# A change to a kernel

A Trainium2 kernel in raw Bass. Each change is traced through the code before it is run; then its result is given, and at the end why.

## The inputs

From the reference program:

~~~python
kernel_name = 'mk_decoder_postln_d2_seqx_r2_1117a1'
~~~

The reference program's inputs, by name, type and shape:

~~~text
x: float32 [8, 100, 512]
ctx_1024: float32 [8, 722, 512]
mask_BxS2_ik0: int32 [8, 722]
L0_attn_lmlg: float32 [512]
L0_attn_theta: float32 [512]
L0_attn_last_conv_init: float32 [512]
L0_xattn_Wq: float32 [512, 512]
L0_xattn_bq: float32 [512]
L0_xattn_Wk: float32 [512, 512]
L0_xattn_bk: float32 [512]
L0_xattn_Wv: float32 [512, 512]
L0_xattn_bv: float32 [512]
L0_xattn_Wo: float32 [512, 512]
L0_xattn_bo: float32 [512]
L0_ffn_U1: float32 [512, 128]
L0_ffn_V1: float32 [128, 2048]
L0_ffn_b1: float32 [2048]
L0_ffn_U2: float32 [2048, 128]
L0_ffn_V2: float32 [128, 512]
L0_ffn_b2: float32 [512]
L1_attn_Wq: float32 [512, 512]
L1_attn_Wk: float32 [512, 512]
L1_attn_Wv: float32 [512, 512]
L1_attn_Wo: float32 [512, 512]
L1_attn_gn_weight: float32 [512]
L1_attn_gn_bias: float32 [512]
L1_xattn_Wq: float32 [512, 512]
L1_xattn_Wkv: float32 [512, 1024]
L1_xattn_Wproj: float32 [512, 512]
L1_xattn_bproj: float32 [512]
L1_ffn_w1_w: float32 [2048, 512]
L1_ffn_w1_s: float32 [2048]
L1_ffn_w2_w: float32 [2048, 512]
L1_ffn_w2_s: float32 [2048]
L1_ffn_h1_w: float32 [2048, 2048]
L1_ffn_h1_s: float32 [2048]
L1_ffn_h2_w: float32 [2048, 2048]
L1_ffn_h2_s: float32 [2048]
L1_ffn_w3_w: float32 [512, 2048]
L1_ffn_w3_s: float32 [512]
~~~

## The kernel

This version passes the check below. Parts that the changes do not touch are left out, as marked.

~~~python
import concourse.bass as bass
from concourse import mybir
from contextlib import ExitStack
from collections import namedtuple
NB, T, D = 8, 100, 512
KEYS = 722
H, HD = 16, 32
P = 128
C = D // P
TOK = NB * T
HALF = TOK // 2
G = H // C
# ... lines 13 to 17 left out
KA = 512
# ... lines 19 to 25 left out
STACK = 3 * HD
# ... lines 27 to 50 left out
PAIRS = H // 2
# ... lines 52 to 60 left out
def decoder_kernel(nc, d):
    fp32, f32r, i32 = mybir.dt.float32, mybir.dt.float32r, mybir.dt.int32
    ACT, ALU, AX = mybir.ActivationFunctionType, mybir.AluOpType, mybir.AxisListType
    top = [-(-nc.sbuf_base // 64) * 64]
    LIMIT = nc.sbuf_usable_end
    def at(name, shape, dt):
        n = 4
        for x in shape[1:]:
            n *= x
        t = nc.alloc_sbuf_tensor_at(name, shape, dt, offset=top[0])
        top[0] += -(-n // 32) * 32
        assert top[0] <= LIMIT, (name, top[0], LIMIT)
        return t
# ... lines 74 to 76 left out
    with ctx:
# ... lines 78 to 90 left out
        mhalf = at("mhalf", [P, H], fp32)
# ... lines 92 to 94 left out
        resid = at("resid", [T, 2, D], fp32)
        rows = at("rows", [T, D], fp32)
        phase_at = top[0]
        wkv_at = top[0]
        wk, wv = pair("wk", [P, C, D]), pair("wv", [P, C, D])
        wqo_at = top[0]
        wqo = pair("wqo", [P, C, D])
        craw_at = top[0]
        ctx_raw = at("ctx_raw", [P, 2, KEYS], fp32)
# ... lines 104 to 109 stand in the diff
        conv_at = top[0]
        top[0] = kT_at
        ctx_more = at("ctx_more", [P, 2, KEYS], fp32)
        top[0] = conv_at
        kS = at("kS", [P, 2, G, KEYS], f32r)
# ... lines 115 to 121 stand in the diff
        mask_raw, maskb = at("mask_raw", [NB, KEYS], i32), at("maskb", [NB, KEYS], fp32)
        top[0] = raw_at + 4 * BLK
        rinv, lows = at("rinv", [P, C, T], fp32), at("lows", [P, C, T], fp32)
        top[0] = y_at + 4 * D
        oT_hi = at("oT_hi", [P, C, T], f32r)
        top[0] = resid_at + 4 * D
        oT = Pair(oT_hi, at("oT_lo", [P, C, T], f32r))
        top[0] = shared_end
# ... lines 130 to 133 left out
        top[0] = conv_at
# ... lines 135 to 139 left out
        top[0] = shared_end
        acc = at("acc", [P, C, TOK], fp32)
        top[0] = wkv_at
        v1, u2 = pair("v1", [P, FF]), pair("u2", [P, M, RANK])
        assert top[0] <= wqo_at
        top[0] = cT_at
# ... lines 146 to 148 left out
        top[0] = vv_at
        f_act, f_g = at("f_act", [P, 4, HALF], fp32), pair("f_g", [P, 4, HALF])
        assert top[0] <= kT_at
        top[0] = wkv_at
# ... lines 153 to 155 left out
        top[0] = wqo_at
# ... lines 157 to 161 left out
        top[0] = cT_at
# ... lines 163 to 166 left out
        top[0] = vv_at
# ... lines 168 to 173 left out
        top[0] = kT_at
        rk, rv = pair("rk", [P, C, D]), pair("rv", [P, C, D])
        cosx, sinx = at("cosx", [P, 2, HALF], fp32), at("sinx", [P, 2, HALF], fp32)
        top[0] = shared_end
# ... lines 178 to 182 left out
        k_dram = nc.dram_tensor("k_parts", (2, P, 2, KEYS), fp32, kind="Internal").ap()
        mask_dram = nc.dram_tensor("mask_bias", (NB, KEYS), fp32, kind="Internal").ap()
        def ps(name, n):
            return ctx.enter_context(nc.psum_tensor(name, [P, n], fp32))
        psS = [ps("psS0", 2 * KA), ps("psS1", 2 * KA)]
        psT = ps("psT", 2 * KA)
        psO = ps("psO", KA)
        psJ = ps("psJ", KA)
# ... lines 191 to 196 stand in the diff
        st_view = [t[:, :].rearrange("p (i n) -> p i n", i=2)[:, :, 0:HK * T] for t in st_bank]
        bank4b = [psT[:, 0:KA], psT[:, KA:2 * KA], psO[:, :], psJ[:, :]]
        consts_in, conv_in, x_in, small_ready = sem("consts_in"), sem("conv_in"), sem("x_in"), sem("small_ready")
# ... lines 200 to 202 left out
        ln_in, ln_y, ln_stat, ln_mv = sem("ln_in"), sem("ln_y"), sem("ln_stat"), sem("ln_mv")
        ln_eps, ln_rstd, ln_x = sem("ln_eps"), sem("ln_rstd"), sem("ln_x")
        tx_mm, tx_hi, tx_lo = sem("tx_mm"), sem("tx_hi"), sem("tx_lo")
        conv_done = sem("conv_done")
        out_done = sem("out_done")
# ... lines 208 to 216 stand in the diff
                         "v_lo s_mm decayed p_hi p_lo pv_mm g_sum g_mean g_dev g_sq g_sum2 g_eps g_root g_norm to_mm "
                         "o_affine o_hi o_lo")
        E = sems("ffn1_", "blk_used w_mm silu gated g_hi g_lo m_mm act conv_hi conv_lo")
        rows_in, apart = sem("rows_in"), sem("apart")
        def wait(eng, s, v):
            if isinstance(v, int) and v <= 0:
                return
            eng.wait_ge(s, v)
        def wait_apart(eng, s, v):
            wait(eng, s, v)
            if not isinstance(v, int):
                eng.sem_inc(apart, 1)
        def block_parts(name, i, w):
# ... lines 230 to 232 left out
            src = raw[:, n % 2, 0:wide]
            if len(w.hi.shape) == 2:
                sl = slice(wide * i, wide * (i + 1))
                return w.hi[:, sl], w.lo[:, sl], src
            k = wide // w.hi.shape[-1]
            sl = slice(k * i, k * (i + 1))
            return w.hi[:, sl, :], w.lo[:, sl, :], src.rearrange("p (a b) -> p a b", a=k)
# ... lines 240 to 245 stand in the diff
            nc.tensor.matmul(out, st[0], mv_[1], start=False, stop=False)
            return nc.tensor.matmul(out, st[1], mv_[0], start=False, stop=last)
        def col(name, c):
# ... lines 249 to 253 left out
        def _(sp):
            def blocks(name, k0, k):
                for i in range(k0, k0 + k):
# ... lines 257 to 267 stand in the diff
            def keys_out(L, b, g, i):
                k0, kn = HALVES[i]
# ... lines 270 to 288 stand in the diff
                    sp.wait_ge(A.q_lo, 2 * C * L + u + 1)
                    sp.dma_start(q_dram[:, :, m, h * HALF:(h + 1) * HALF].rearrange("x p t -> p x t"),
                                 qst[:, u % 2, :, :].bitcast(fp32)).then_inc((A.q_out0, A.q_out1)[h], 16)
            def queries_in(L, b, g):
                wait_apart(sp, A.st_mm, H * (b + NB * L) + G * (g + 1) - H)
                for r, x in enumerate((0, 0, 1)):
                    sp.dma_start(qS[HD * r:HD * (r + 1), G * g:G * (g + 1), :].bitcast(fp32),
                                 q_dram[x, :, g, bass.ds(b * T, T)].rearrange("(j p) t -> p j t", j=G))\
                      .then_inc((A.qs_in0, A.qs_in1, A.qs_in2, A.qs_in3)[g], 16)
# ... lines 298 to 333 stand in the diff
                with nc.sync.Fori(0, NB - 1) as b:
                    batch(b, False)
                batch(NB - 1, True)
            def row(n, k):
                sp.dma_start(rows[:, :], d[n][:, :].broadcast_to([T, D])).then_inc(rows_in, 16)
# ... lines 339 to 347 stand in the diff
            sp.dma_start(mask_raw[:, :], d["mask"]).then_inc(A.mask_in, 16)
            blocks("wv0", 0, 2)
            blocks("wq0", 0, 2)
            sp.wait_ge(A.mask_done, 1)
            sp.dma_start(mask_dram[:, :], maskb[:, :]).then_inc(A.mask_out, 16)
            keys_out(0, 0, 0, 0)
            keys_out(0, 0, 0, 1)
# ... lines 355 to 357 left out
            sp.wait_ge(A.o_scaled, NB)
            for n, k in (("u1", 1), ("v1", 2), ("u2", 2), ("v2", 1), ("rq", 2)):
                blocks(n, 0, k)
            sp.wait_ge(A.resid_done, NB)
# ... lines 362 to 365 left out
            sp.wait_ge(F.acc_mm, 2 * M)
            for t, n in ((ctab, "cos"), (stab, "sin"), (rotm, "rotm"), (decay, "decay")):
# ... lines 368 to 374 stand in the diff
            for n in ("wk1", "wv1", "wq1"):
                blocks(n, 0, 2)
            keys_out(1, 0, 0, 0)
            keys_out(1, 0, 0, 1)
# ... lines 379 to 381 left out
            sp.wait_ge(A.o_scaled, 2 * NB)
            with nc.sync.Fori(0, FFN_PAIRS) as i:
                for e in range(2):
                    sp.wait_ge(w_split, 2 * i + (BLOCKS["w12"] + e - 1))
                    sp.dma_start(raw[:, e, :], d["ffn"][bass.ds(2 * i + e, 1)].rearrange("a p n -> (a p) n"))\
                      .then_inc(raw_in[e], 16)
            for b in range(NB):
                sp.wait_ge(ln_x, LN_LAST + b + 1)
# ... lines 390 to 392 left out
        def _(pool):
            def split_lo(name, i, w):
                n = BLOCKS[name] + i
                hi, lo, src = block_parts(name, i, w)
                pool.wait_ge(w_hi, n + 1)
# ... lines 398 to 405 stand in the diff
                nc.gpsimd.tensor_tensor(pT[:, h % 4, :, T:2 * T], p[:, h % 2, :].rearrange("p (k t) -> p k t", k=NKC),
                                        pT[:, h % 4, :, 0:T], ALU.subtract).then_inc(A.pt_lo, 1)
            def low_values(L, b):
                B = b + NB * L
                wait_apart(pool, A.u_done, PAIRS * B + PAIRS)
                wait_apart(pool, A.pt_lo, H * B + H)
                for j in range(G):
                    r = HD * (1 + j % 2)
                    wait_apart(pool, A.x_done, G * B + j)
                    nc.gpsimd.tensor_copy(lows[HD * j:HD * (j + 1), :, :], heads_sum[r:r + HD, j:H:G, :])                      .then_inc(A.x_done, 1)
                wait_apart(pool, A.x_done, G * B + G)
            def pads(n):
                nc.gpsimd.memset(vv[:, :, :, 2 * HD:3 * HD].bitcast(fp32), 1.0).then_inc(A.pads, 1)
                pool.wait_ge(A.pads, n + 1)
                nc.gpsimd.memset(kS[STACK:TROWS, :, :, :].bitcast(fp32), 1.0).then_inc(A.pads, 1)
                nc.gpsimd.memset(qS[STACK:TROWS, :, :].bitcast(fp32), 1.0).then_inc(A.pads, 1)
                pool.wait_ge(A.pads, n + 3)
            def root(n, s):
                wait_apart(pool, ln_mv, n + 1)
                nc.gpsimd.tensor_scalar(veps[:, s, :], mv[:, s, 1:2], EPS, None, ALU.add).then_inc(ln_eps, 1)
                wait_apart(pool, ln_eps, n + 1)
                nc.gpsimd.tensor_tensor(rstd[:, s, :], veps[:, s, :], mhalf[0:T, 0:1], ALU.pow).then_inc(ln_rstd, 1)
            def add_bias(L, b, s, n, done):
                wait_apart(pool, ln_y, n - (0 if s is None else 1))
                s = s or 0
                nc.gpsimd.tensor_tensor(resid[:, s, :], x_res[:, b, :], rows[:, :], ALU.add).then_inc(done, 1)
            def attention(L, base):
                def batch(b, last, first=False):
# ... lines 434 to 442 stand in the diff
                    low_values(L, b)
                pool.wait_ge(rows_in, 16 + 32 * L)
                batch(0, False, first=True)
# ... lines 446 to 448 left out
                root(base + NB - 1, 0)
# ... lines 450 to 453 left out
            nc.gpsimd.memset(nmx[:, :, :], 1.0).then_inc(A.pads, 1)
# ... lines 455 to 458 left out
            pool.wait_ge(A.mask_in, 16)
            nc.gpsimd.tensor_scalar(maskb[:, :], mask_raw[:, :], 0.0, MASKED, ALU.is_equal, ALU.mult)\
              .then_inc(A.mask_done, 1)
# ... lines 462 to 471 left out
            nc.gpsimd.memset(kS[STACK:STACK + 1, :, :, :].bitcast(fp32), 0.0).then_inc(A.pads, 1)
# ... lines 473 to 487 left out
            def rope_sum(u):
# ... lines 489 to 491 left out
                nc.gpsimd.tensor_tensor(qk[u // (2 * C)][:, m, h * HALF:(h + 1) * HALF], cosx[:, u % 2, :],
                                        sinx[:, u % 2, :], ALU.add).then_inc(R.rope, 1)
# ... lines 494 to 538 left out
            pool.wait_ge(ln_in, LN_RET + NB)
# ... lines 540 to 555 left out
        def _(act):
            def transposed_hi(n, b):
                act.wait_ge(tx_mm, n + 1)
                nc.scalar.activation(xT.hi[:, :, b * T:(b + 1) * T],
                                     tx_bank[n % 4][:, 0:C * T].rearrange("p (c t) -> p c t", c=C), ACT.Copy)\
                  .then_inc(tx_hi, 1)
            def weights_hi(name, i, w):
                n = BLOCKS[name] + i
                hi, _, src = block_parts(name, i, w)
# ... lines 565 to 581 stand in the diff
                    act.wait_ge(A.q_mm, n + 1)
                    if u >= 2:
                        act.wait_ge((A.q_out0, A.q_out1)[u % 2], 16 * (n // 2))
                    dst, src = qst[:, u % 2, 0, :], bank4[u % 4][:, 0:HALF]
                    if L == 0:
                        nc.scalar.activation(dst, src, ACT.Identity, bias=col("bq", u // 2)).then_inc(A.q_hi, 1)
                    else:
                        nc.scalar.activation(dst, src, ACT.Copy).then_inc(A.q_hi, 1)
            def keys_hi(L, b, g, i):
                n = 8 * (b + NB * L) + 2 * g + i
                k0, kn = HALVES[i]
                act.wait_ge(A.k_mm, n + 1)
                wait(act, (A.kd_out0, A.kd_out1)[i], 16 * (C * (b + NB * L) + g))
                dst = kst[:, i, 0, 0:kn]
                if L == 0:
                    nc.scalar.activation(dst, psJ[:, 0:kn], ACT.Identity, bias=col("bk", g)).then_inc(A.k_hi, 1)
                else:
                    nc.scalar.activation(dst, psJ[:, 0:kn], ACT.Copy).then_inc(A.k_hi, 1)
            def values_hi(L, b, j):
                B = b + NB * L
                act.wait_ge(A.v_mm, NKC * B + j + 1)
                if j == 0:
                    wait(act, A.pv_mm, PAIRS * B)
                n = key_rows(j)
                nc.scalar.activation(values_at(vv, n, j, 0),
                                     v_bank[j][0:n, 0:D].rearrange("p (r e c) -> p r e c", e=2, c=HD), ACT.Copy)\
                  .then_inc(A.v_hi, 1)
            def attention(L):
                def probs(b, h):
                    B, e = b + NB * L, h % 2
                    act.wait_ge(A.st_mm, H * B + h + 1)
                    wait(act, A.pt_lo, H * B + h - 1)
                    nc.scalar.activation(p[:, e, :].rearrange("p (i n) -> p i n", i=2), st_view[e], ACT.Exp,
                                         scale=SCALE).then_inc(A.exped, 1)
                def probs_hi(b, h):
                    B, e = b + NB * L, h % 2
                    if e == 0:
                        wait(act, A.pv_mm, PAIRS * B + h // 2 - 1)
                    nc.scalar.activation(pT[:, h % 4, :, 0:T].rearrange("p (i k) t -> p i k t", i=2),
                                         st_view[e].rearrange("p i (k t) -> p i k t", k=HK), ACT.Exp, scale=SCALE)\
                      .then_inc(A.pt_hi, 1)
                def max_rows(b, t):
                    act.wait_ge(A.t_mm, PAIRS * (b + NB * L) + t + 1)
# ... lines 625 to 634 stand in the diff
                    cp.then_inc(A.z_done, 1)
                def batch(b, last):
                    for t in range(PAIRS):
# ... lines 638 to 651 left out
                        else:
                            if t < PAIRS - 1:
                                max_rows(b, t + 1)
                            probs(b, 2 * t + 1)
                            probs_hi(b, 2 * t + 1)
                    if not last:
# ... lines 658 to 664 stand in the diff
                        keys_hi(L, b + 1, 2, 0)
                    act.wait_ge(A.o_biased if L == 0 else A.o_scaled, b + 1 + (NB if L else 0))
                    nc.scalar.activation(oT.hi[:, :, :], oraw[:, :, :], ACT.Copy).then_inc(A.o_hi, 1)
# ... lines 668 to 695 left out
            for b in range(NB):
                act.wait_ge(ln_in, LN_CONV + b + 1)
                wait(act, ln_x, LN_CONV + b - 1)
                nc.scalar.activation(y[:, b % 2, :], ln_bank[b % 2][0:T, :], ACT.Copy).then_inc(ln_y, 1)
# ... lines 700 to 713 left out
            act.wait_ge(ln_in, LN_ATT0 + NB)
# ... lines 715 to 724 left out
            for u in range(2 * M):
                act.wait_ge(F.h_mm, u + 1)
                wait(act, F.h_lo, u - 3)
# ... lines 728 to 737 left out
            for u in range(R_UNITS):
                m, h = u // 2 % C, u % 2
                act.wait_ge(R.q_mm, u + 1)
                nc.scalar.activation(qk[u // (2 * C)][:, m, h * HALF:(h + 1) * HALF], bank4[u % 4][:, 0:HALF],
                                     ACT.Copy).then_inc(R.q_raw, 1)
            def operands_hi(b):
                ts = bass.ds(b * T, T)
                wait_apart(act, R.v_mm, b)
                nc.scalar.activation(xb.hi[:, :, :], xT.hi[:, :, ts], ACT.Copy)
                nc.scalar.activation(xb.lo[:, :, :], xT.lo[:, :, ts], ACT.Copy).then_inc(R.x_ready, 1)
# ... lines 748 to 752 left out
                nc.scalar.activation(kb.hi[:, :, :], qk[1][:, :, ts], ACT.Copy).then_inc(R.kb_hi, 1)
            def probs_hi(b, g):
                act.wait_ge(R.decayed, C * b + g + 1)
                wait(act, R.pv_mm, C * b + g - 1)
                nc.scalar.activation(pb.hi[:, g % 2, :], p_raw[:, g % 2, :], ACT.Copy).then_inc(R.p_hi, 1)
            def ffn_hi(i, e):
                act.wait_ge(raw_in[e], 16 * i + 16 * (BLOCKS["w12"] // 2 + 1))
                nc.scalar.activation(fw.hi[:, e, :], raw[:, e, :], ACT.Copy).then_inc(w_hi, 1)
            def retention_values_hi(b):
                act.wait_ge(R.v_mm, b + 1)
                wait(act, R.pv_mm, C * b)
                nc.scalar.activation(vb.hi[:, :], psT[0:T, 0:D], ACT.Copy).then_inc(R.v_hi, 1)
# ... lines 765 to 837 left out
            for stage, (name, steps, func) in enumerate((("h1s", M, ACT.Gelu), ("h2s", M, ACT.Gelu),
                                                         ("w3s", C, ACT.Copy))):
                if stage:
                    act.wait_ge(E.m_mm, 2 * M * stage)
                    act.wait_ge(E.act, 2 * M * stage)
                    for k in range(M):
                        nc.scalar.activation(hid.hi[:, k, :], h_act[:, k, :], ACT.Copy).then_inc(E.conv_hi, 1)
# ... lines 845 to 865 left out
        def _(dve):
# ... lines 867 to 871 left out
            def norm_stats(n, s, src):
                nc.vector.bn_stats(stats[:, s, :], src).then_inc(ln_stat, 1)
                wait_apart(dve, ln_stat, n + 1)
                nc.vector.bn_aggr(mv[:, s, :], stats[:, s, :]).then_inc(ln_mv, 1)
            def norm_apply(n, s, src, b):
                dve.wait_ge(ln_rstd, n + 1)
                nc.vector.tensor_scalar(x_res[:, b, :], src,
                                        mv[:, s, 0:1], rstd[:, s, :], ALU.subtract, ALU.mult).then_inc(ln_x, 1)
            def transposed_lo(n, b):
                dve.wait_ge(tx_hi, n + 1)
                sl = slice(b * T, (b + 1) * T)
                nc.vector.tensor_tensor(xT.lo[:, :, sl],
                                        tx_bank[n % 4][:, 0:C * T].rearrange("p (c t) -> p c t", c=C),
                                        xT.hi[:, :, sl], ALU.subtract).then_inc(tx_lo, 1)
            def keys_lo(L, b, g, i):
                kn = HALVES[i][1]
                dve.wait_ge(A.k_hi, 8 * (b + NB * L) + 2 * g + i + 1)
                hi, lo = kst[:, i, 0, 0:kn], kst[:, i, 1, 0:kn]
                if L == 0:
                    nc.vector.scalar_tensor_tensor(lo, psJ[:, 0:kn], col("bk", g), hi, ALU.add, ALU.subtract)\
                      .then_inc(A.k_lo, 1)
                else:
                    nc.vector.tensor_tensor(lo, psJ[:, 0:kn], hi, ALU.subtract).then_inc(A.k_lo, 1)
            def queries_lo(L):
                for u in range(2 * C):
                    dve.wait_ge(A.q_hi, 2 * C * L + u + 1)
                    hi, lo, src = qst[:, u % 2, 0, :], qst[:, u % 2, 1, :], bank4[u % 4][:, 0:HALF]
                    if L == 0:
                        nc.vector.scalar_tensor_tensor(lo, src, col("bq", u // 2), hi, ALU.add, ALU.subtract)\
                          .then_inc(A.q_lo, 1)
                    else:
                        nc.vector.tensor_tensor(lo, src, hi, ALU.subtract).then_inc(A.q_lo, 1)
            def values_lo(L, b, j):
                dve.wait_ge(A.v_hi, NKC * (b + NB * L) + j + 1)
                n = key_rows(j)
                nc.vector.tensor_tensor(values_at(vv, n, j, 1),
                                        v_bank[j][0:n, 0:D].rearrange("p (r e c) -> p r e c", e=2, c=HD),
# ... lines 909 to 916 stand in the diff
                    wait_apart(dve, A.s_mm, H * (b + NB * L) + h + 1)
                    nc.vector.tensor_reduce(nraw[:, h % 2:h % 2 + 1], psS[0][0:T, 0:KEYS], AX.X, ALU.max, negate=True)\
                      .then_inc(A.maxed, 1)
# ... lines 920 to 939 stand in the diff
                    dve.wait_ge(A.x_done, G * B + G)
                    nc.vector.tensor_tensor(oraw[:, :, :], oraw[:, :, :], lows[:, :, :], ALU.add).then_inc(A.o_sum, 1)
                    dve.wait_ge(A.o_sum, B + 1)
                    dve.wait_ge(A.r_done, B + 1)
                    nc.vector.tensor_tensor(oraw[:, :, :], oraw[:, :, :], rinv[:, :, :], ALU.mult).then_inc(A.o_scaled, 1)
                    if L == 0:
                        dve.wait_ge(A.o_scaled, B + 1)
# ... lines 947 to 952 stand in the diff
                        if t >= 2:
# ... lines 954 to 959 stand in the diff
                            keys_lo(L, b, *KEYS_AT[t])
                        if t in NEXT_KEYS_AT and not last:
# ... lines 962 to 968 stand in the diff
                    heads_out(b, PAIRS - 2)
                    heads_out(b, PAIRS - 1)
# ... lines 971 to 984 left out
                    dve.wait_ge(A.o_hi, B + 1)
                    nc.vector.tensor_tensor(oT.lo[:, :, :], oraw[:, :, :], oT.hi[:, :, :], ALU.subtract)\
                      .then_inc(A.o_lo, 1)
# ... lines 988 to 998 stand in the diff
                max_parts(0, 0)
                batch(0, False, first=True)
# ... lines 1001 to 1006 stand in the diff
            MAGIC = 1.5 * 2.0 ** 23
            def reduce_angle(x, n):
                chain(nc.vector.tensor_scalar(n, x, 1.0 / 6.283185307179586, MAGIC, ALU.mult, ALU.add))
                chain(nc.vector.tensor_scalar(n, n, -MAGIC, None, ALU.add))
                for part in TWO_PI:
                    chain(nc.vector.scalar_tensor_tensor(x, n, -part, x, ALU.mult, ALU.add))
# ... lines 1013 to 1016 left out
            chain(nc.vector.tensor_tensor(dec[:, :, :], kvec[:, :, :],
                                          e1[:, :].unsqueeze(2).to_broadcast([P, C, TAPS]), ALU.mult))
            assert link[0] == CH_DEC
            chain(nc.vector.tensor_tensor(ang[:, :, :], kvec[:, :, :],
                                          th[:, :].unsqueeze(2).to_broadcast([P, C, TAPS]), ALU.mult))
# ... lines 1022 to 1036 left out
            for k in range(1, NB):
                for c in range(C):
                    dve.wait_ge(conv_done, C * (k - 1) + c + 1)
                    nc.vector.scalar_tensor_tensor(acc[:, c, k * T:TOK], cin[:, c, 0:TOK - k * T], taps[:, c, k:k + 1],
                                                   acc[:, c, k * T:TOK], ALU.mult, ALU.add).then_inc(conv_done, 1)
# ... lines 1042 to 1051 left out
            for b in range(NB):
                dve.wait_ge(ln_y, LN_CONV + b + 1)
# ... lines 1054 to 1065 left out
            def norm(n, b, s, src, other):
                dve.wait_ge(ln_in, n + 1)
                dve.wait_ge(ln_x, n - 1 if s is not None else n)
                s = s or 0
                nc.vector.tensor_tensor(y[:, s, :], src, other, ALU.add).then_inc(ln_y, 1)
                dve.wait_ge(ln_y, n + 1)
# ... lines 1072 to 1089 left out
            for u in range(2 * M):
                dve.wait_ge(F.h_act, u + 1)
                wait(dve, F.acc_mm, u - 3)
# ... lines 1093 to 1104 left out
            for u in range(R_UNITS):
                dve.wait_ge(R.rot_mm, u + 1)
                wait(dve, R.rope, u - 1)
# ... lines 1108 to 1124 left out
            def retention_dve(b, cur=True, prev=True, before=True, after=True):
# ... lines 1126 to 1169 left out
                if cur:
                    dve.wait_ge(R.pv_mm, C * b + C)
                    nc.vector.tensor_reduce(gsum[:, :], heads(psO[0:T, 0:D]), AX.X, ALU.add).then_inc(R.g_sum, 1)
                    dve.wait_ge(R.g_sum, b + 1)
                    nc.vector.tensor_scalar(gneg[:, :], gsum[:, :], -1.0 / HD, None, ALU.mult).then_inc(R.g_mean, 1)
# ... lines 1175 to 1187 left out
            dve.wait_ge(ln_in, LN_RET + NB)
# ... lines 1189 to 1210 left out
            def gate_parts(i, q):
# ... lines 1212 to 1215 left out
                nc.vector.tensor_tensor(hid.lo[sl], gated[:, q % 2, :], hid.hi[sl], ALU.subtract).then_inc(E.g_lo, 1)
# ... lines 1217 to 1229 left out
        def _(pe):
            def keys(L, b, g, i, weights=None):
                B = b + NB * L
                k0, kn = HALVES[i]
                wait(pe, A.k_lo, 8 * B + 2 * g + i)
                if g == 0 and i == 0 and not weights:
                    pe.wait_ge(A.ctx_even, 2 * B + 2)
                    pe.wait_ge(A.ctx_odd, 2 * B + 2)
                for c in range(C):
                    if weights:
                        pe.wait_ge(w_split, BLOCKS[weights] + c // 2 + 1)
                        pe.wait_ge((A.ctx_even, A.ctx_odd)[c % 2], 2 * B + c // 2 + 1)
# ... lines 1242 to 1244 left out
                mm.then_inc(A.k_mm, 1)
            def values(L, b, j):
                B = b + NB * L
                if j < 2:
                    wait(pe, A.pt_hi, H * B - 1)
                elif j < 4:
                    wait(pe, A.pt_hi, H * B)
                else:
                    pe.wait_ge(A.v_lo, NKC * B + j - 3)
# ... lines 1254 to 1257 left out
                mm.then_inc(A.v_mm, 1)
            def transpose_x(n, b):
                pe.wait_ge(ln_x, n + 1)
                wait(pe, tx_lo, n - 3)
# ... lines 1262 to 1265 left out
            def queries(L, w):
                for u in range(2 * C):
                    m, h = u // 2, u % 2
                    wait(pe, A.q_lo, 2 * C * L + u - 3)
# ... lines 1270 to 1272 left out
                                   (xT.hi[:, c, tk], xT.lo[:, c, tk]), c == 0, c == C - 1)
                    mm.then_inc(A.q_mm, 1)
            def attention(L, base):
# ... lines 1276 to 1284 stand in the diff
                        if k0 and h % 2 == 0:
                            wait(pe, A.rows_set, PAIRS * B + h // 2)
                        mm = nc.tensor.matmul(psS[0][0:T, k0:k0 + kn], qS[0:SROWS, h, :],
                                              kS[0:SROWS, g % 2, j, k0:k0 + kn], start=True, stop=True)
                    mm.then_inc(A.s_mm, 1)
                def max_turned(b, t):
                    pe.wait_ge(A.nm, PAIRS * (b + NB * L) + t + 1)
                    for e in range(2):
                        mm = nc.tensor.transpose(psS[0][0:3, KEYS + e * T:KEYS + (e + 1) * T], nmx[:, e, :],
                                                 ident[0:T, 0:T])
                    mm.then_inc(A.t_mm, 1)
                def scores_turned(b, h):
                    B = b + NB * L
                    g, j = divmod(h, G)
                    if h % 2 == 0:
                        pe.wait_ge(A.rows_set, PAIRS * B + h // 2 + 1)
                    if h < 2:
                        pe.wait_ge(A.v_lo, NKC * (B + 1))
                    wait(pe, A.pt_hi, H * B + h - 1)
# ... lines 1304 to 1308 left out
                    mm.then_inc(A.st_mm, 1)
                def weighted(b, h):
                    B, t, e = b + NB * L, h // 2, h % 2
                    pe.wait_ge(A.pt_lo, H * B + h + 1)
                    if e == 0:
                        wait(pe, A.u_done, PAIRS * B + t)
                    if h == 0:
                        wait(pe, ln_y, base + b)
# ... lines 1317 to 1322 left out
                def batch(b, last):
# ... lines 1324 to 1360 left out
                    pe.wait_ge(A.o_lo, b + 1 + (NB if L else 0))
                    pe.wait_ge(A.u_done, PAIRS * (b + NB * L) + PAIRS)
# ... lines 1363 to 1365 left out
                    mm.then_inc(ln_in, 1)
# ... lines 1367 to 1382 left out
            for b in range(NB):
                if b == 0:
                    pe.wait_ge(conv_done, C * (NB + 1))
                wait(pe, ln_y, LN_CONV + b - 1)
# ... lines 1387 to 1647 left out
~~~

## The check

Each version is built for the chip and then run in the instruction-level simulator with its race detector on. The run must end, and the outputs must be finite and agree with the reference within bounds. A version can fail by a data race, a semaphore race, a deadlock, NaN or inf, wrong values, a read of memory that it has not written, or a refusal by the build. The simulator fills memory that was never written with NaN and refuses most reads of bytes that still belong to an earlier tile.

## Change 1, to the kernel above

~~~diff
--- before.py
+++ after.py
@@ -104,6 +104,9 @@
         cT_at = top[0]
         cT = pair("cT", [P, C, KEYS])
         vv_at = top[0]
+        top[0] = cT_at + 4 * (C + 2) * KEYS
+        ctx_late = at("ctx_late", [P, 2, KEYS], fp32)
+        top[0] = vv_at
         vv = at("vv", [P, NKC, H // 2, VB], f32r)
         kT_at = top[0]
         kst = at("kst", [P, 2, 2, KH], f32r)
@@ -115,7 +118,7 @@
         qS = at("qS", [P, H, T], f32r)
         u_at = top[0]
         heads_sum = at("heads_sum", [STACK, H, T], fp32)
-        nraw, nmx = at("nraw", [T, 2], fp32), at("nmx", [T, 2, 3], fp32)
+        nmx = at("nmx", [T, 2, 3], fp32)
         top[0] = u_at
         qst = at("qst", [P, 2, 2, HALF], f32r)
         top[0] = u_at
@@ -191,6 +194,7 @@
         ln_bank = [psO[:, :], psJ[:, :]]
         bank4 = [t[:, i:i + KA] for i in (0, KA) for t in psS]
         tx_bank = bank4
+        nraw = psS[0][0:T, KEYS + 2 * T:KEYS + 2 * T + 2]
         st_bank = [psS[1], psT]
         v_bank = [psS[1][:, 0:KA], psS[1][:, KA:2 * KA], psT[:, 0:KA], psT[:, KA:2 * KA], psS[1][:, 0:KA],
                   psS[1][:, KA:2 * KA]]
@@ -208,9 +212,9 @@
         ffn0_resid = sem("ffn0_resid")
         def sems(prefix, names):
             return namedtuple("Sems", names)(*[sem(prefix + n) for n in names.split()])
-        A = sems("att_", "ctx_in0 ctx_in1 more_in ctx_hi ctx_even ctx_odd k_mm k_hi k_lo kd_out0 kd_out1 ks_in0 ks_in1 v_mm v_hi v_lo "
+        A = sems("att_", "ctx_in0 ctx_in1 more_in ctx_hi ctx_even ctx_odd k_mm k_hi k_lo kd_out0 kd_out1 ks_in0 ks_in1 ks_in2 ks_in3 v_mm v_hi v_lo "
                          "q_mm q_hi q_lo q_out0 q_out1 qs_in0 qs_in1 qs_in2 qs_in3 s_mm maxed nm_hi nm t_mm rows_set st_mm exped pt_hi pt_lo pv_mm "
-                         "u_done r_done z_done x_done o_sum o_scaled o_biased o_hi o_lo resid_done mask_in mask_done "
+                         "u_done sums r_done z_done x_done o_sum o_scaled o_biased o_hi o_lo resid_done mask_in mask_done "
                          "mask_out pads")
         F = sems("ffn0_", "p_mm p_hi p_lo h_mm h_act h_hi h_lo acc_mm q_hi q_lo")
         R = sems("ret_", "tables_in q_mm q_raw rot_mm cos sin rope zero kb_hi k_ready x_ready q_hi q_ready v_mm v_hi "
@@ -240,6 +244,10 @@
         def values_at(t, n, j, part):
             v = t[0:n, j].rearrange("p r (x c) -> p r x c", x=5)
             return v[:, :, part:part + 4:3, :]
+        def context_part(b, c):
+            if c < 2:
+                return ctx_raw[:, c, :]
+            return ctx_more[:, c - 2, :] if isinstance(b, int) and b == 0 else ctx_late[:, c - 2, :]
         FFN0_W = {"u1": u1, "v1": v1, "u2": u2, "v2": v2}
         def three(out, st, mv_, first, last, n=None):
             nc.tensor.matmul(out, st[0], mv_[0], start=first, stop=False)
@@ -257,11 +265,16 @@
                     n = BLOCKS[name] + i
                     wait(sp, w_split, n - 1)
                     sp.dma_start(raw[:, n % 2, :], d[name][i]).then_inc(raw_in[n % 2], 16)
-            def context(L, b, cs):
-                for c in cs:
-                    wait_apart(sp, (A.ctx_even, A.ctx_odd)[c % 2], 2 * (NB * L + b) + c // 2)
-                    sp.dma_start(ctx_raw[:, c % 2, :], d["ctxT"][c, :, bass.ds(b * KEYS, KEYS)])\
-                      .then_inc((A.ctx_in0, A.ctx_in1)[c % 2], 16)
+            def context(L, b):
+                for c in range(2):
+                    wait_apart(sp, (A.ctx_even, A.ctx_odd)[c], 2 * (NB * L + b))
+                    sp.dma_start(ctx_raw[:, c, :], d["ctxT"][c, :, bass.ds(b * KEYS, KEYS)])\
+                      .then_inc((A.ctx_in0, A.ctx_in1)[c], 16)
+            def context_rest(L, b):
+                wait_apart(sp, A.k_mm, 2 * C * (NB * L + b))
+                for c in range(2, C):
+                    sp.dma_start(ctx_late[:, c - 2, :], d["ctxT"][c, :, bass.ds(b * KEYS, KEYS)])\
+                      .then_inc(A.more_in, 16)
             def context_more():
                 for c in range(2, C):
                     sp.dma_start(ctx_more[:, c % 2, :], d["ctxT"][c, :, 0:KEYS]).then_inc(A.more_in, 16)
@@ -270,19 +283,20 @@
                 wait_apart(sp, A.k_lo, 8 * (NB * L + b) + (2 * g + i + 1))
                 sp.dma_start(k_dram[g % 2, :, :, k0:k0 + kn], kst[:, i, :, 0:kn].bitcast(fp32))\
                   .then_inc((A.kd_out0, A.kd_out1)[i], 16)
-            def keys_in(L, b, g):
-                B = b + NB * L
+            def keys_in(L, b, t):
+                B, g, j = b + NB * L, t // 2, 2 * (t % 2)
                 wait_apart(sp, A.kd_out0, 16 * C * B + 16 * (g + 1))
                 wait_apart(sp, A.kd_out1, 16 * C * B + 16 * (g + 1))
-                wait_apart(sp, A.st_mm, H * B + G * (g - 1))
+                wait_apart(sp, A.st_mm, H * B + 2 * t - 6)
+                ks_in = (A.ks_in0, A.ks_in1, A.ks_in2, A.ks_in3)[t % 4]
                 for r, x in enumerate((0, 1, 0)):
-                    sp.dma_start(kS[HD * r:HD * (r + 1), g % 2, :, :].bitcast(fp32),
-                                 k_dram[g % 2, :, x, :].rearrange("(j p) n -> p j n", j=G))\
-                      .then_inc((A.ks_in0, A.ks_in1)[g % 2], 16)
+                    sp.dma_start(kS[HD * r:HD * (r + 1), g % 2, j:j + 2, :].bitcast(fp32),
+                                 k_dram[g % 2, HD * j:HD * (j + 2), x, :].rearrange("(j p) n -> p j n", j=2))\
+                      .then_inc(ks_in, 16)
                 if L == 1:
-                    sp.dma_start(kS[STACK:STACK + 1, g % 2, :, :].bitcast(fp32),
-                                 mask_dram[bass.ds(b, 1), :].unsqueeze(1).to_broadcast([1, G, KEYS]))\
-                      .then_inc((A.ks_in0, A.ks_in1)[g % 2], 16)
+                    sp.dma_start(kS[STACK:STACK + 1, g % 2, j:j + 2, :].bitcast(fp32),
+                                 mask_dram[bass.ds(b, 1), :].unsqueeze(1).to_broadcast([1, 2, KEYS]))\
+                      .then_inc(ks_in, 16)
             def queries_out(L):
                 for u in range(2 * C):
                     m, h = u // 2, u % 2
@@ -298,36 +312,43 @@
             def attention_loads(L):
                 def batch(b, last):
                     if not last:
-                        context(L, b + 1, (0, 1))
+                        context(L, b + 1)
                     keys_out(L, b, 2, 1)
-                    keys_in(L, b, 2)
+                    keys_in(L, b, 4)
+                    keys_out(L, b, 3, 0)
+                    keys_in(L, b, 5)
                     if not last:
                         queries_in(L, b + 1, 0)
-                    keys_out(L, b, 3, 0)
                     keys_out(L, b, 3, 1)
                     if not last:
-                        context(L, b + 1, (2, 3))
-                    keys_in(L, b, 3)
+                        context_rest(L, b + 1)
+                    keys_in(L, b, 6)
+                    keys_in(L, b, 7)
                     if not last:
                         queries_in(L, b + 1, 1)
                         queries_in(L, b + 1, 2)
                         keys_out(L, b + 1, 0, 0)
                         keys_out(L, b + 1, 0, 1)
                         keys_in(L, b + 1, 0)
+                        keys_in(L, b + 1, 1)
                         keys_out(L, b + 1, 1, 0)
                         queries_in(L, b + 1, 3)
                         keys_out(L, b + 1, 1, 1)
-                        keys_in(L, b + 1, 1)
+                        keys_in(L, b + 1, 2)
+                        keys_in(L, b + 1, 3)
                         keys_out(L, b + 1, 2, 0)
                 def first():
                     keys_in(L, 0, 0)
+                    keys_in(L, 0, 1)
                     keys_out(L, 0, 1, 0)
                     keys_out(L, 0, 1, 1)
-                    keys_in(L, 0, 1)
                     queries_out(L)
                     sp.wait_ge(A.q_out0, 16 * C * (L + 1))
                     sp.wait_ge(A.q_out1, 16 * C * (L + 1))
-                    for g in range(C):
+                    queries_in(L, 0, 0)
+                    keys_in(L, 0, 2)
+                    keys_in(L, 0, 3)
+                    for g in range(1, C):
                         queries_in(L, 0, g)
                     keys_out(L, 0, 2, 0)
                 first()
@@ -339,9 +360,8 @@
             sp.dma_start(cols[:, :], d["cols"]).then_inc(conv_in, 16)
             sp.dma_start(kvec[:, :, :], d["kvec"]).then_inc(conv_in, 16)
             blocks("wk0", 0, 2)
-            context(0, 0, (0,))
+            context(0, 0)
             sp.dma_start(cin[:, :, :], d["xT"]).then_inc(x_in, 16)
-            context(0, 0, (1,))
             context_more()
             sp.dma_start(ident[:, :], d["ident"]).then_inc(consts_in, 16)
             row("bo", 0)
@@ -368,7 +388,7 @@
                 sp.dma_start(t[:], d[n]).then_inc(R.tables_in, 16)
             blocks("ro", 0, 2)
             sp.wait_ge(R.rope, R_UNITS)
-            context(1, 0, (0, 1))
+            context(1, 0)
             context_more()
             sp.wait_ge(ffn0_resid, NB)
             row("bproj", 2)
@@ -398,8 +418,7 @@
                 nc.gpsimd.tensor_tensor(lo, src, hi, ALU.subtract).then_inc(w_split, 1)
             def context_lo(L, b, c):
                 wait_apart(pool, A.ctx_hi, 4 * (b + NB * L) + c + 1)
-                src = ctx_more if isinstance(b, int) and b == 0 and c >= 2 else ctx_raw
-                nc.gpsimd.tensor_tensor(cT.lo[:, c, :], src[:, c % 2, :], cT.hi[:, c, :], ALU.subtract)\
+                nc.gpsimd.tensor_tensor(cT.lo[:, c, :], context_part(b, c), cT.hi[:, c, :], ALU.subtract)\
                   .then_inc((A.ctx_even, A.ctx_odd)[c % 2], 1)
             def probs_lo(L, b, h):
                 wait_apart(pool, A.pt_hi, H * (b + NB * L) + h + 1)
@@ -434,9 +453,9 @@
                     for t in range(PAIRS):
                         probs_lo(L, b, 2 * t)
                         probs_lo(L, b, 2 * t + 1)
-                        if t == 0 and not first:
+                        if t == 1 and not first:
                             root(base + b - 1, 0)
-                        if t == 1:
+                        if t == 2:
                             add_bias(L, b, None, base + b, A.resid_done)
                         if t in CONTEXT_AT and not last:
                             context_lo(L, b + 1, CONTEXT_AT[t][0])
@@ -565,17 +584,11 @@
                 act.wait_ge(raw_in[n % 2], 16 * (n // 2 + 1))
                 nc.scalar.activation(hi, src, ACT.Copy).then_inc(w_hi, 1)
             def context_hi(L, b, c):
-                src = ctx_raw
-                if not isinstance(b, int) or b:
-                    act.wait_ge((A.ctx_in0, A.ctx_in1)[c % 2], 16 * (2 * b + c // 2 + (2 * NB - 1) * L))
-                elif c < 2:
-                    act.wait_ge((A.ctx_in0, A.ctx_in1)[c], 16 + 16 * (2 * NB - 1) * L)
-                else:
-                    act.wait_ge(A.more_in, 32 + 32 * L)
-                    src = ctx_more
+                B = b + NB * L
+                act.wait_ge((A.ctx_in0, A.ctx_in1, A.more_in, A.more_in)[c], (16, 16, 32, 32)[c] * (B + 1))
                 if c == 0:
-                    wait(act, A.k_mm, 2 * C * (b + NB * L))
-                nc.scalar.activation(cT.hi[:, c, :], src[:, c % 2, :], ACT.Copy).then_inc(A.ctx_hi, 1)
+                    wait(act, A.k_mm, 2 * C * B)
+                nc.scalar.activation(cT.hi[:, c, :], context_part(b, c), ACT.Copy).then_inc(A.ctx_hi, 1)
             def queries_hi(L):
                 for u in range(2 * C):
                     n = 2 * C * L + u
@@ -625,10 +638,14 @@
                     nc.scalar.activation(qS[STACK:TROWS, 2 * t:2 * t + 2, :],
                                          psS[0][0:3, KEYS:KEYS + 2 * T].rearrange("p (e t) -> p e t", e=2), ACT.Copy)\
                       .then_inc(A.rows_set, 1)
-                def high_values(b):
+                def sums_and_high_values(b):
                     B = b + NB * L
                     act.wait_ge(A.u_done, PAIRS * B + PAIRS)
                     wait(act, A.o_lo, B)
+                    for j in range(G):
+                        r = 2 * HD * (1 - j % 2)
+                        cp = nc.scalar.activation(rinv[HD * j:HD * (j + 1), :, :], heads_sum[r:r + HD, j:H:G, :], ACT.Copy)
+                    cp.then_inc(A.sums, 1)
                     for j in range(G):
                         r = HD * (j % 2)
                         cp = nc.scalar.activation(oraw[HD * j:HD * (j + 1), :, :], heads_sum[r:r + HD, j:H:G, :], ACT.Copy)
@@ -658,7 +675,7 @@
                         values_hi(L, b + 1, 0)
                         values_hi(L, b + 1, 1)
                         keys_hi(L, b + 1, 1, 1)
-                    high_values(b)
+                    sums_and_high_values(b)
                     if not last:
                         values_hi(L, b + 1, 2)
                         values_hi(L, b + 1, 3)
@@ -909,8 +926,7 @@
                                         values_at(vv, n, j, 0), ALU.subtract).then_inc(A.v_lo, 1)
             def context_lo(L, b, c):
                 dve.wait_ge(A.ctx_hi, 4 * (b + NB * L) + c + 1)
-                src = ctx_more if isinstance(b, int) and b == 0 and c >= 2 else ctx_raw
-                nc.vector.tensor_tensor(cT.lo[:, c, :], src[:, c % 2, :], cT.hi[:, c, :], ALU.subtract)\
+                nc.vector.tensor_tensor(cT.lo[:, c, :], context_part(b, c), cT.hi[:, c, :], ALU.subtract)\
                   .then_inc((A.ctx_even, A.ctx_odd)[c % 2], 1)
             def attention(L, base):
                 def head_max(b, h):
@@ -920,20 +936,17 @@
                 def max_parts(b, t):
                     B = b + NB * L
                     dve.wait_ge(A.maxed, H * B + 2 * t + 2)
-                    nc.vector.tensor_copy(nmx[:, :, 1].bitcast(f32r), nraw[:, :]).then_inc(A.nm_hi, 1)
+                    nc.vector.tensor_copy(nmx[:, :, 1].bitcast(f32r), nraw).then_inc(A.nm_hi, 1)
                     dve.wait_ge(A.nm_hi, PAIRS * B + t + 1)
-                    nc.vector.tensor_tensor(nmx[:, :, 2], nraw[:, :], nmx[:, :, 1], ALU.subtract).then_inc(A.nm, 1)
+                    nc.vector.tensor_tensor(nmx[:, :, 2], nraw, nmx[:, :, 1], ALU.subtract).then_inc(A.nm, 1)
                 def heads_out(b, t):
                     dve.wait_ge(A.pv_mm, PAIRS * (b + NB * L) + t + 1)
                     nc.vector.tensor_reduce(heads_sum[:, 2 * t:2 * t + 2, :],
                                             psO[0:STACK, 0:4 * T].rearrange("p (e x t) -> p e t x", e=2, x=2), AX.X,
                                             ALU.add).then_inc(A.u_done, 1)
                 def inverse_sums(b):
-                    dve.wait_ge(A.u_done, PAIRS * (b + NB * L) + PAIRS)
-                    for j in range(G):
-                        r = 2 * HD * (1 - j % 2)
-                        rc = nc.vector.reciprocal(rinv[HD * j:HD * (j + 1), :, :], heads_sum[r:r + HD, j:H:G, :])
-                    rc.then_inc(A.r_done, 1)
+                    dve.wait_ge(A.sums, b + NB * L + 1)
+                    nc.vector.reciprocal(rinv[:, :, :], rinv[:, :, :]).then_inc(A.r_done, 1)
                 def outputs(b):
                     B = b + NB * L
                     dve.wait_ge(A.z_done, B + 1)
@@ -947,6 +960,12 @@
                         nc.vector.tensor_tensor(oraw[:, :, :], oraw[:, :, :],
                                                 cols4("bv", C).unsqueeze(2).to_broadcast([P, C, T]), ALU.add)\
                           .then_inc(A.o_biased, 1)
+                def add_residual(b):
+                    dve.wait_ge(A.resid_done, b + NB * L + 1)
+                    dve.wait_ge(ln_in, base + b + 1)
+                    dve.wait_ge(ln_x, base + b)
+                    nc.vector.tensor_tensor(y[:, 0, :], psO[0:T, 0:D], resid[:, 0, :], ALU.add).then_inc(ln_y, 1)
+                    dve.wait_ge(ln_y, base + b + 1)
                 def batch(b, last, first=False):
                     B = b + NB * L
                     for t in range(PAIRS):
@@ -954,6 +973,8 @@
                             heads_out(b, t - 2)
                         if t < PAIRS - 1:
                             head_max(b, 2 * t + 2)
+                            if t == 0 and not first:
+                                add_residual(b - 1)
                             head_max(b, 2 * t + 3)
                             max_parts(b, t + 1)
                         if t in KEYS_AT:
@@ -962,7 +983,7 @@
                             keys_lo(L, b + 1, *NEXT_KEYS_AT[t])
                         if t == 0 and not first:
                             norm_stats(base + b - 1, 0, y[:, 0, :])
-                        if t == 2 and not first:
+                        if t == 3 and not first:
                             norm_apply(base + b - 1, 0, y[:, 0, :], b - 1)
                         if t in CONTEXT_AT and not last:
                             context_lo(L, b + 1, CONTEXT_AT[t][1])
@@ -988,11 +1009,6 @@
                     if not last:
                         values_lo(L, b + 1, 4)
                         values_lo(L, b + 1, 5)
-                    dve.wait_ge(A.resid_done, B + 1)
-                    dve.wait_ge(ln_in, base + b + 1)
-                    dve.wait_ge(ln_x, base + b)
-                    nc.vector.tensor_tensor(y[:, 0, :], psO[0:T, 0:D], resid[:, 0, :], ALU.add).then_inc(ln_y, 1)
-                    dve.wait_ge(ln_y, base + b + 1)
                 head_max(0, 0)
                 keys_lo(L, 0, 2, 0)
                 head_max(0, 1)
@@ -1001,6 +1017,7 @@
                 with nc.vector.Fori(1, NB - 1) as b:
                     batch(b, False)
                 batch(NB - 1, True)
+                add_residual(NB - 1)
                 norm_stats(base + NB - 1, 0, y[:, 0, :])
                 norm_apply(base + NB - 1, 0, y[:, 0, :], NB - 1)
             TWO_PI = (6.28125, 1.9350051879882812e-03, 3.0199159819567e-07)
@@ -1276,9 +1293,10 @@
                 def scores(b, h):
                     B = b + NB * L
                     g, j = divmod(h, G)
+                    if j % 2 == 0:
+                        n = 48 * (2 * b + g // 2 + 1) if L == 0 else 64 * (2 * b + g // 2 + 1) + 48 * 2 * NB
+                        pe.wait_ge((A.ks_in0, A.ks_in1, A.ks_in2, A.ks_in3)[h // 2 % 4], n)
                     if j == 0:
-                        n = 48 * (2 * b + g // 2 + 1) if L == 0 else 64 * (2 * b + g // 2 + 1) + 48 * 2 * NB
-                        pe.wait_ge((A.ks_in0, A.ks_in1)[g % 2], n)
                         pe.wait_ge((A.qs_in0, A.qs_in1, A.qs_in2, A.qs_in3)[g], 48 * (B + 1))
                     wait(pe, A.maxed, H * B + h)
                     for k0, kn in PIECES:
~~~

### Trace

1. Hunks in order.
- `ctx_late` is placed over part of `cT`.
- `nraw` leaves SBUF and becomes `psS[0][0:T, 922:924]`.
- New semaphores `ks_in2`, `ks_in3` and `sums`.
- `context_part` picks `ctx_raw`, `ctx_more` or `ctx_late`.
- SP: `context` is split, and `context_rest` posts on `more_in`. `keys_in` now works per head pair t, on `ks_in[t % 4]`. The batch and `first` orders are changed.
- The prologue loads both context rows together.
- Pool: `root` moves to t=1 and `add_bias` to t=2.
- ACT: new context thresholds, and ACT copies the sums into `rinv`.
- DVE: in-place reciprocal over `rinv`; `add_residual` moves into the next batch; `norm_apply` moves to t=3.
- PE: `scores` waits for keys at every even j.

2. `ctx_late` bytes. `cT.hi` takes 4·4·722 = 11552 bytes, a multiple of 32, so `cT.lo` starts there if `pair` lays hi then lo. The offset 4·6·722 = 17328 is 5776 into lo, which is rows 2 and 3, and the end is 23104 = `vv_at`. `context_lo` for c=2 then computes lo = ctx_late − hi over the same addresses, element for element. `context_rest(b+1)` waits `k_mm >= 8(B+1)`, after the last key matmul of batch b. Values of b precede its turned scores through `pe.wait_ge(A.v_lo, NKC*(B+1))`; ACT already uses the same `k_mm` line for overwriting row 0 of hi. The key matmuls waited for the context lo writes. Closed on printed lines, apart from the unseen layout helper.

3. Context counts. `ctx_in0/1` gain 16 per batch and `more_in` gains 32, from `context_more` at b=0 and `context_rest` at b=1..7. At B=0: 16 and 32. At B=3: 64 and 128. At L=1, b=0: 144 and 288. These match `(16,16,32,32)[c]*(B+1)`. Both c=2 and c=3 wait for the full 32. `ctx_raw` is refilled after ctx_even/ctx_odd reach 2(B+1), when its readers are done. Closed.

4. `nraw` in PSUM: does PE write its bank while DVE reads it? Columns 922-923 lie in the second bank of `psS0`. `max_parts` reads it after `maxed` reaches 2t+2, which also releases scores of the next even head. But `if k0 and h % 2 == 0: wait(pe, A.rows_set, PAIRS*B + h//2)` holds the nonzero piece; rows_set follows t_mm, which follows `nm`, the second DVE read. A piece at k0=0 of at most 512 columns stays in the first bank. The odd head comes between two `head_max` calls, under the `maxed` wait. `start=True` clears bits, not data, as the Trainium skill's PSUM page states. The write is fp32, and each DVE instruction has one PSUM tensor input. Closed.

5. `rinv`. ACT copies 32-partition blocks from `heads_sum` at r=64 or 0, shape [32,4,100], as the old reciprocal did. `wait(act, A.o_lo, B)` follows the previous DVE multiply. `sums` counts B+1, and the reciprocal waits for it. `heads_sum` is reused only after `z_done`, which ACT posts later. Could DVE wait for `sums` before giving ACT its `keys_lo`? The call site of `inverse_sums` is left out, so this stays unsettled and carries little weight.

6. `add_residual(b-1)` in batch b. PE `weighted(b,0)` waits `ln_y >= base+b`, so psO is kept. Pool `add_bias(b)` has the same wait before it rewrites resid. Pool's root at t=1 needs `norm_stats` from DVE t=0; `norm_apply` at t=3 needs root. The tail adds batch 7. Closed.

7. kS slots and counts. For t=4, the old occupants are heads 0 and 1; `st_mm >= HB+2` equals HB+2·4−6. For t=0, HB−6 means heads 8 and 9 of the previous batch are done. For t=7, HB+8 frees heads 6 and 7. Each semaphore gets 48 at t and again at t+4, or 64 with the mask: `48*(2*b+g//2+1)` fits. The L=1 carry is 48·16 = 768, which fits too. Closed.

8. SP order. `keys_out(b,3,0)` now precedes `keys_in(b,5)`. The kd_out threshold of 48 was already met by `keys_in(b,4)`, so the extra increments cannot satisfy it early. No printed wait makes `k_lo` of (3,0) need heads 10 or 11. No cycle found.

9. `k_dram` reuse: what stops `keys_out(0,2,0)` from overwriting `k_dram[0]` while `keys_in(0,1)` reads partitions 64..127 of it? `keys_out` waits only `k_lo >= 5`. Formerly one `ks_in0` count covered all four heads. `scores(0,0)` waited for it, and DVE runs `head_max(0,0)`, then `keys_lo(0,2,0)`. So k_lo=5 implied s_mm=1, which implied the entire group-0 load had finished.

10. After the change, of the key loads `scores(0,0)` waits only for `ks_in0 >= 48`, heads 0 and 1. Heads 2 and 3 come through `ks_in1`, first waited for in `scores(0,2)`. That call also waits `maxed >= 2`, which `head_max(0,1)` posts. DVE issues `keys_lo(0,2,0)` before `head_max(0,1)`, so k_lo=5 does not depend on `ks_in1`.

11. Can another SP wait close it? After `keys_in(0,1)`, SP waits on k_lo, kd_out, q_lo, q_out and queue-side counts, none posted by that load. The Trainium skill's DMA page says completion is not FIFO per issuing engine and nothing orders DMAs across the 16 engines. Its guarantee that earlier reads have finished is for one queue of one SDMA engine. The load reads 64 partitions and the store writes 128, so shares need not match by engine. Thus no printed wait for `ks_in1` stands between the read of `k_dram[0,64:128,:,k0:..]` and the write of `k_dram[0,:,:,k0:..]`. The long query phase makes a numerical error unlikely.

12. The same loss of a direct `ks_in` wait can affect later groups. `keys_out(b,3,0)` must follow `keys_in(b,3)`, whose count is met only at `scores(b,6)`, while the old group wait came at `scores(b,4)`. The `KEYS_AT` positions are left out, so only the first case is traced.

13. Ranking. Aliasing of `ctx_late`, the PSUM home of `nraw` and the residual move close on printed waits. The unseen `inverse_sums` call is only a possible hang. The strongest suspicion is the DRAM write-after-read on `k_dram[0]`, whose direct `ks_in0` wait was split away. A detector that credits same-queue DMA order could still accept it. The forecast is a data race between `keys_in(0,1)` and `keys_out(0,2,0)`.

Verdict before the run: it fails with a data race (chance of passing: 40 in 100).

### Result

The version was refused by the build.

~~~text
AssertionError: SBUF tensor ctx_late_72 offset=150416 not aligned to 32
  line 1663, in kernel: decoder_kernel(nc, d)
  line 108, in decoder_kernel: ctx_late = at("ctx_late", [P, 2, KEYS], fp32)
  line 70, in at: t = nc.alloc_sbuf_tensor_at(name, shape, dt, offset=top[0])
~~~

## Trying a fix

The message reports `ctx_late` at offset 150416, which is 16 past a multiple of 32. The added `top[0] = cT_at + 4 * (C + 2) * KEYS` adds 17328 bytes, that is 541·32 + 16; `at` rounds sizes, not a start assigned to `top[0]`. Rounding down would overlap the tail of `cT.lo` row 1, and rounding up would run 16 bytes into `vv`. A repair therefore needs exactly rows 2 and 3 without a separate allocation: an fp32 view of `cT.lo`.

The build stopped before any race check. Steps 9 to 11 suspect a separate ordering gap, that `keys_out` can overwrite `k_dram` while a split load still reads it. Waiting there for the previous loads' full counts covers both parities, including the later groups of step 12.

~~~diff
--- before.py
+++ after.py
@@ -105,7 +105,5 @@
         cT = pair("cT", [P, C, KEYS])
         vv_at = top[0]
-        top[0] = cT_at + 4 * (C + 2) * KEYS
-        ctx_late = at("ctx_late", [P, 2, KEYS], fp32)
-        top[0] = vv_at
+        ctx_late = cT.lo[:, 2:C, :].bitcast(fp32)
         vv = at("vv", [P, NKC, H // 2, VB], f32r)
         kT_at = top[0]
@@ -282,4 +280,7 @@
                 k0, kn = HALVES[i]
                 wait_apart(sp, A.k_lo, 8 * (NB * L + b) + (2 * g + i + 1))
+                n = 48 * (2 * b + g // 2) if L == 0 else 64 * (2 * b + g // 2) + 48 * 2 * NB
+                for s in ((A.ks_in0, A.ks_in1), (A.ks_in2, A.ks_in3))[g % 2]:
+                    wait_apart(sp, s, n)
                 sp.dma_start(k_dram[g % 2, :, :, k0:k0 + kn], kst[:, i, :, 0:kn].bitcast(fp32))\
                   .then_inc((A.kd_out0, A.kd_out1)[i], 16)
~~~

The view allocates nothing, so the refused offset disappears and `vv` keeps its place. Each added wait counts only loads that SP issued earlier: 48 before `keys_out(0, 2, 0)`, and 768 at the start of L=1, so these waits cannot form a cycle. Remaining risks are the view's dtype in the unseen `pair`, the unseen call of `inverse_sums`, and the new PSUM home of `nraw`. Passing is more likely than not. Chance of passing: 64 in 100.

The patched version was refused by the build.

~~~text
DOES NOT COMPILE: [INTERNAL_ERROR] [NCC_INLA001] Unhandled exception with message: === BIR verification failed ===
Reason: Instruction output is consumed by FP32r matmult I-6138 but is not rounded to FP32r
Instruction: I-361
Opcode: DMACopy
Instruction Source: (DMACopy: I-361)Source Kernel "kernel:"File "kernel.py",line 274
Output index: 0
Argument AP:
Access Pattern: [[2888,128],[1,722]]
Offset: 1444
Memory Location: {cT_lo_71}@SB<0,144640>(128x11552)#Internal DebugInfo: <cT_lo_71||[128, 4, 722]>
[cut]
~~~

### A second try, on top of the first

The run shows that the alignment fault is gone and that the first patch fell short. It replaced the separate fp32 tensor by a view, so the DMA of `context_rest` now writes the f32r tensor itself. The message (cut after its stack's start) names `cT_lo_71`, offset 1444, which is 2·722 elements: row 2. A matmul reads that tensor as f32r, and `bitcast(fp32)` does not make the DMA's output rounded.

The raw rows need an fp32 tensor of their own, placed on the same bytes but with an aligned start. `cT_lo_71` lies at 144640 = 4520·32, which is `cT_at` 133088 plus 11552. A four-row alias placed there and sliced to rows 2 and 3 supplies this; its end is exactly `vv_at`. The subtraction in `context_lo` still writes `cT.lo` as before.

~~~diff
--- before.py
+++ after.py
@@ -105,5 +105,7 @@
         cT = pair("cT", [P, C, KEYS])
         vv_at = top[0]
-        ctx_late = cT.lo[:, 2:C, :].bitcast(fp32)
+        top[0] = cT_at + 4 * C * KEYS
+        ctx_late = at("ctx_late", [P, C, KEYS], fp32)[:, 2:C, :]
+        top[0] = vv_at
         vv = at("vv", [P, NKC, H // 2, VB], f32r)
         kT_at = top[0]
~~~

The start 144640 is a multiple of 32, and 11552 bytes end at 156192, which is `vv_at`, so no neighbour is touched. The DMA writes an fp32 tensor, and only the subtraction's f32r output reaches the matmuls from `cT.lo`. The in-place rows match element for element. What remains is the race check, which has not run yet: the `k_dram` waits, `nraw` in PSUM and the left-out call of `inverse_sums`. Chance of passing: 70 in 100.

The patched version passed the check.

The run confirms the aligned base and the fp32 alias; the patched version was not run on a chip. The patch cures the refusal and keeps the change. Try 1's "without a separate allocation" is false: the passing patch allocates `ctx_late` separately. The waits in `keys_out` supply a direct order for the transfers of steps 9 to 11. The pass does not show that the check needs them.

## Why change 1 failed

The allocator's rule concerns a tensor's declared base, not a row inside it. Before the change the raw rows 2 and 3 had no tensor of their own inside `cT.lo`: they arrived in `ctx_raw` or `ctx_more`.

The Trainium skill's SBUF page asks only that an operand start at a multiple of its element size, 4 bytes here, which row 2 meets. The objection is the builder's own rule about placement. The passing patch leaves the raw rows at byte 150416, where the refused version had them, and moves only the declared base.

In these builds the verifier's f32r rule went by the named tensor. With the fp32 alias the DMA still writes raw fp32 into the same bytes, and the subtraction in `context_lo` rewrites them before the key matmuls read them.

On a chip. The build refuses this version, so no program exists and nothing reaches a chip.

The trace in hindsight. Step 2 went wrong. It noted that 11552 is "a multiple of 32", then wrote "The offset 4·6·722 = 17328" without applying the same test. The base was assumed to be acceptable because its bytes fell exactly on rows 2 and 3 of `cT.lo`. The printed helper hints at the granularity: the first `top` is rounded to 64 and every size to 32.

Step 13 then made the race on `k_dram[0]`, argued in steps 9 to 11, the verdict, but the build refused the version first. Steps 9 to 11 themselves hold only for the direct wait: no printed wait for `ks_in1` stands before `keys_out(0,2,0)`. The failing version never ran, so that finding was not tested there. The patched version adds waits in `keys_out` that order those transfers, so its pass does not show whether the detector would have reported the race. Step 13 ranked that race without first asking whether each new allocation could be built.

To carry over. When a change places a tensor at a hand-computed offset through `alloc_sbuf_tensor_at`, take that offset modulo 32 before tracing any ordering. An offset at a row boundary inside an aligned buffer need not be aligned, since one row of 722 fp32 values is 2888 bytes.
